# A change to a kernel

A Trainium2 kernel in Tile. Each change is traced through the code before it is run; then its result is given, and at the end why.

## The inputs

From the reference program:

~~~python
kernel_name = 'mk_adj_seq_d4_adj_256_b119c5'
~~~

The reference program's inputs, by name, type and shape:

~~~text
x: float32 [3327, 256]
adj: int32 [3327, 3327]
L0_gnn_Wt: float32 [64, 256]
L0_gnn_bt: float32 [64]
L0_gnn_Wa: float32 [1, 64]
L0_gnn_ba: float32 [1]
L0_gnn_Wp: float32 [256, 64]
L0_gnn_bp: float32 [256]
L0_gnn_gamma: float32 [256]
L0_gnn_beta: float32 [256]
L1_gnn_w_qkv: float32 [256, 768]
L1_gnn_w_proj: float32 [256, 256]
L1_gnn_b_proj: float32 [256]
L1_gnn_w1: float32 [256, 1024]
L1_gnn_b1: float32 [1024]
L1_gnn_w2: float32 [1024, 256]
L1_gnn_b2: float32 [256]
L1_gnn_g1: float32 [256]
L1_gnn_be1: float32 [256]
L1_gnn_g2: float32 [256]
L1_gnn_be2: float32 [256]
L2_gnn_w_qkv: float32 [256, 768]
L2_gnn_w_proj: float32 [256, 256]
L2_gnn_b_proj: float32 [256]
L2_gnn_w1: float32 [256, 1024]
L2_gnn_b1: float32 [1024]
L2_gnn_w2: float32 [1024, 256]
L2_gnn_b2: float32 [256]
L2_gnn_g1: float32 [256]
L2_gnn_be1: float32 [256]
L2_gnn_g2: float32 [256]
L2_gnn_be2: float32 [256]
L3_gnn_w_qkv: float32 [256, 768]
L3_gnn_w_proj: float32 [256, 256]
L3_gnn_b_proj: float32 [256]
L3_gnn_w1: float32 [256, 1024]
L3_gnn_b1: float32 [1024]
L3_gnn_w2: float32 [1024, 256]
L3_gnn_b2: float32 [256]
L3_gnn_g1: float32 [256]
L3_gnn_be1: float32 [256]
L3_gnn_g2: float32 [256]
L3_gnn_be2: float32 [256]
~~~

## The kernel

This version passes the check below. Parts that the changes do not touch are left out, as marked.

~~~python
from contextlib import ExitStack
import concourse.bass as bass
import concourse.tile as tile
from concourse import mybir
from concourse.masks import make_identity
from concourse._compat import with_exitstack
FP = mybir.dt.float32
BF = mybir.dt.bfloat16
I32 = mybir.dt.int32
AF = mybir.ActivationFunctionType
ALU = mybir.AluOpType
AX = mybir.AxisListType
PSUM = bass.MemoryType.PSUM
DRAM = bass.MemoryType.DRAM
P = 128
N = 3327
D = 256
HEADS = 8
HD = D // HEADS
FF = 1024
H0 = 64
LAYERS = (1, 2, 3)
EPS = 1e-5
NEG0 = -9000000000000000.0
DROP = -1e30
NONE_LEFT = -5e29
NB = (N + P - 1) // P
ROWS = [min(P, N - i * P) for i in range(NB)]
GROUPS = [list(range(g, min(g + 4, NB))) for g in range(0, NB, 4)]
# ... lines 30 to 37 stand in the diff
    ps_big = ctx.enter_context(tc.tile_pool(name="ps_big", bufs=2, space=PSUM))
    ps_tr = ctx.enter_context(tc.tile_pool(name="ps_tr", bufs=2, space=PSUM))
    ps_acc = ctx.enter_context(tc.tile_pool(name="ps_acc", bufs=2, space=PSUM))
    small = ctx.enter_context(tc.tile_pool(name="small", bufs=4))
    ident = const.tile([P, P], FP, name="ident")
    make_identity(nc, ident)
    ident_bf = const.tile([P, P], BF, name="ident_bf")
    nc.vector.tensor_copy(ident_bf, ident)
    ones = const.tile([P, P], FP, name="ones")
    nc.vector.memset(ones, 1.0)
    mhalf = const.tile([P, 4], FP, name="mhalf")
    nc.vector.memset(mhalf, -0.5)
    x_sb = const.tile([P, NB, D], FP, name="x_sb")
    nc.vector.memset(x_sb[96:P, NB - 1, :], 0.0)
    mask_dr = [dram.tile([ROWS[i], N], BF, name=f"mask{i}") for i in range(NB)]
    def rsigma(mv, n, name):
        r = small.tile([P, 4], FP, tag="rsig", name=f"rsig_{name}")
        nc.gpsimd.tensor_scalar(r[:, :n], mv[:, :n, 1], EPS, None, ALU.add)
        nc.gpsimd.tensor_tensor(r[:, :n], r[:, :n], mhalf[:, :n], ALU.pow)
        return r
    def moments(views, name):
        mv = small.tile([P, 4, 2], FP, tag="mv", name=f"mv_{name}")
        for j, v in enumerate(views):
            st = small.tile([P, 6], FP, tag="st", name=f"st_{name}_{j}")
            nc.vector.bn_stats(st, v)
            nc.vector.bn_aggr(mv[:, j, :], st)
        return mv, rsigma(mv, len(views), name)
    with tc.tile_pool(name="l0", bufs=1) as l0, tc.tile_pool(name="l0w", bufs=2) as l0w:
        wt_raw = l0.tile([H0, D], FP, name="wt_raw")
        nc.sync.dma_start(wt_raw, ins["L0_gnn_Wt"])
        wp_raw = l0.tile([P, 2, H0], FP, name="wp_raw")
        nc.sync.dma_start(wp_raw, ins["L0_gnn_Wp"].rearrange("(c p) h -> p c h", p=P))
        row = l0.tile([1, 3 * D + 2 * H0 + 1], FP, name="row")
        at = {}
        o = 0
        for name, n in (("gamma", D), ("beta", D), ("bp", D), ("bt", H0), ("Wa", H0), ("ba", 1)):
            src = ins[f"L0_gnn_{name}"]
            nc.sync.dma_start(row[:, o:o + n], src if len(src.shape) == 2 else src[None, :])
            at[name] = row[:, o:o + n]
            o += n
        for i in range(NB):
            nc.sync.dma_start(x_sb[:ROWS[i], i, :], ins["x"][i * P:i * P + ROWS[i], :])
        wtT = l0.tile([P, 2, H0], FP, name="wtT")
        wpT = l0.tile([H0, D], FP, name="wpT")
        pt = ps_tr.tile([P, TB, P], FP, tag="tr", name="pt_w")
        for c in range(2):
            nc.tensor.transpose(pt[:, c, :H0], wt_raw[:, c * P:(c + 1) * P], ident[:H0, :H0])
            nc.tensor.transpose(pt[:H0, 2 + c, :], wp_raw[:, c, :], ident)
        nc.vector.tensor_copy(wtT, pt[:, 0:2, :H0])
        nc.vector.tensor_copy(wpT.rearrange("h (c p) -> h c p", p=P), pt[:H0, 2:4, :])
        def over_partitions(name, n):
            t = l0.tile([P, n], FP, name=f"b_{name}")
            ps = ps_acc.tile([P, D], FP, tag="acc", name=f"pb_{name}")
            nc.tensor.matmul(ps[:, :n], ones[0:1, :], at[name], start=True, stop=True)
            nc.scalar.copy(t, ps[:, :n])
            return t
        gam_b = over_partitions("gamma", D)
        bet_b = over_partitions("beta", D)
        wa_b = over_partitions("Wa", H0)
        ba_b = over_partitions("ba", 1)
        h_sb = l0.tile([P, NB, H0 + 1], FP, name="h_sb")
        nc.vector.memset(h_sb, 1.0)
        for blocks in GROUPS:
            g = blocks[0]
            gr = sum(ROWS[i] for i in blocks)
            pb = ps_big.tile([P, 2, 512], FP, tag="big", name=f"px_{g}")
            for j, i in enumerate(blocks):
                for c in range(2):
                    nc.tensor.transpose(pb[:, c, j * P:j * P + ROWS[i]],
                                        x_sb[:ROWS[i], i, c * P:(c + 1) * P],
                                        ident[:ROWS[i], :ROWS[i]])
            xT = l0w.tile([P, 2, 512], FP, tag="xT", name=f"xT_{g}")
# ... lines 110 to 112 left out
                ps = ps_acc.tile([P, D], FP, tag="acc", name=f"ph_{i}")
# ... lines 114 to 116 left out
                nc.tensor.matmul(ps[:r, :H0], ones[0:1, :r], at["bt"], start=False, stop=True)
                nc.scalar.copy(h_sb[:r, i, :H0], ps[:r, :H0])
        ph = ps_acc.tile([P, D], FP, tag="acc", name="phsum")
# ... lines 120 to 123 left out
        hsum = l0.tile([P, H0], FP, name="hsum")
        nc.scalar.copy(hsum, ph[:, :H0])
        big = [P, NB, H0]
        t3 = l0.tile(big, FP, name="t3")
# ... lines 128 to 132 left out
        acc = l0.tile([P, NB, H0 + 1], FP, name="acc0")
# ... lines 134 to 136 left out
            a32 = l0w.tile([P, N], I32, tag="a32", name=f"a32_{i}")
            nc.sync.dma_start(a32[:r], ins["adj"][i * P:i * P + r, :])
            abf = l0w.tile([P, N], BF, tag="abf", name=f"abf_{i}")
# ... lines 140 to 143 left out
            pa = ps_acc.tile([P, D], FP, tag="acc", name=f"pa_{i}")
# ... lines 145 to 147 left out
                aT = l0w.tile([P, 8, P], FP, tag="aT", bufs=3, name=f"aT_{i}_{k0}")
# ... lines 149 to 160 left out
        def sv(name):
            return l0.tile([P, NB], FP, name=name)
        deg = acc[:, :, H0]
        non, ga, fa, m1, m0, tt = (sv(n) for n in ("non", "ga", "fa", "m1", "m0", "tt"))
# ... lines 165 to 173 left out
        mx = sv("mx")
# ... lines 175 to 186 left out
        nb = l0.tile(big, FP, name="nb")
# ... lines 188 to 195 left out
            nT = l0w.tile([H0, P], FP, tag="nT", name=f"nT_{i}")
            nc.scalar.copy(nT[:, :r], pt[:H0, 0, :r])
            ps = ps_acc.tile([P, D], FP, tag="acc", name=f"pp_{i}")
            nc.tensor.matmul(ps[:r], nT[:, :r], wpT, start=True, stop=False)
            nc.tensor.matmul(ps[:r], ones[0:1, :r], at["bp"], start=False, stop=True)
# ... lines 201 to 205 left out
    keep = ctx.enter_context(tc.tile_pool(name="keep", bufs=1))
    wts = ctx.enter_context(tc.tile_pool(name="wts", bufs=1))
    mkp = ctx.enter_context(tc.tile_pool(name="mkp", bufs=2))
    scp = ctx.enter_context(tc.tile_pool(name="scp", bufs=2))
    ptp = ctx.enter_context(tc.tile_pool(name="ptp", bufs=4))
    work = ctx.enter_context(tc.tile_pool(name="work", bufs=2))
# ... lines 212 to 216 left out
        def get(name):
            return ins[f"L{L}_gnn_{name}"]
        cols = work.tile([16, P], FP, tag="cols", name=f"cols_{L}")
# ... lines 220 to 228 left out
        pt = ps_tr.tile([P, TB, P], FP, tag="tr", name=f"ptc_{L}")
        nc.tensor.transpose(pt[:, 0, :16], cols, ident[:16, :16])
        pv = wts.tile([P, 16], FP, tag="pv", name=f"pv_{L}")
# ... lines 232 to 235 left out
    def norm_T(dst, src_ps, gain, shift, n):
        for c in range(2):
            nc.scalar.activation(dst[:, c, :n], src_ps[:, c, :n], AF.Identity,
                                 bias=shift[:, c:c + 1], scale=gain[:, c:c + 1])
# ... lines 240 to 242 left out
        gr = sum(ROWS[i] for i in blocks)
        mv, rs = moments([x_sb[:, i, :] for i in blocks], f"{L}_{g}")
        pb = ps_big.tile([P, 2, 512], FP, tag="big", name=f"pn_{L}_{g}")
        for j, i in enumerate(blocks):
            xn = work.tile([P, D], FP, tag="xn", name=f"xn_{L}_{i}")
# ... lines 248 to 252 left out
        hT = work.tile([P, 2, 512], FP, tag="hT", name=f"hT_{L}_{g}")
        norm_T(hT, pb, w["g1"], w["be1"], gr)
        for which, dst in ((0, qT), (1, kT)):
            pq = ps_big.tile([P, 2, 512], FP, tag="big", name=f"pq_{L}_{g}_{which}")
# ... lines 257 to 259 left out
                    nc.tensor.matmul(pq[:, m, :gr], w["w_qkv"][:, c, o:o + P], hT[:, c, :gr],
                                     start=(c == 0), stop=(c == 1))
# ... lines 262 to 267 left out
            pv = ps_acc.tile([P, D], FP, tag="acc", name=f"pv_{L}_{i}")
            for c in range(2):
                nc.tensor.matmul(pv[:r], hT[:, c, j * P:j * P + r], w["w_qkv"][:, c, 2 * D:],
                                 start=(c == 0), stop=(c == 1))
            nc.scalar.copy(v_sb[:r, i, :], pv[:r])
    class Block:
        def __init__(self, L, w, i):
            self.L, self.w, self.i, self.r = L, w, i, ROWS[i]
            self.id = f"{L}_{i}"
            self.S = {}
            self.mask = mkp.tile([P, N], BF, tag="mask", name=f"mask_{self.id}")
            nc.sync.dma_start(self.mask[:self.r], mask_dr[i])
            self.nmax = small.tile([P, HEADS], FP, tag="nmax", name=f"nmax_{self.id}")
            self.den = small.tile([P, HEADS], FP, tag="den", name=f"den_{self.id}")
# ... lines 282 to 284 left out
            S = self.S[h] = scp.tile([P, N], FP, tag="S", name=f"S_{self.id}_{h}")
            part = small.tile([P, len(SCH)], FP, tag="part", name=f"part_{self.id}_{h}")
            for n, (c0, cw) in enumerate(SCH):
                pb = ps_big.tile([P, 2, 512], FP, tag="big", name=f"ps_{self.id}_{h}_{n}")
# ... lines 289 to 305 left out
                self.acc = ps_acc.tile([P, D], FP, tag="acc", name=f"pav_{self.id}")
# ... lines 307 to 332 left out
        def project(self):
# ... lines 334 to 347 left out
            oT = work.tile([P, 2, P], FP, tag="oT", name=f"oT_{self.id}")
            nc.vector.tensor_copy(oT[:, :, :r], pt[:, 0:2, :r])
            ps = ps_acc.tile([P, D], FP, tag="acc", name=f"ppr_{self.id}")
            for c in range(2):
                nc.tensor.matmul(ps[:r], oT[:, c, :r], w["w_proj"][:, c, :],
                                 start=(c == 0), stop=False)
            nc.tensor.matmul(ps[:r], ones[0:1, :r], w["b_proj"], start=False, stop=True)
            xi = x_sb[:r, self.i, :]
            nc.vector.tensor_add(xi, xi, ps[:r])
        def norm(self):
            r = self.r
            xi = x_sb[:, self.i, :]
            mv, rs = moments([xi], f"f{self.id}")
            xn = work.tile([P, D], FP, tag="xn", name=f"xf_{self.id}")
            nc.vector.tensor_scalar(xn, xi, mv[:, 0, 0:1], rs[:, 0:1], ALU.subtract, ALU.mult)
            pt = ps_tr.tile([P, TB, P], FP, tag="tr", name=f"ptf_{self.id}")
            for c in range(2):
                nc.tensor.transpose(pt[:, c, :r], xn[:r, c * P:(c + 1) * P], ident[:r, :r])
            self.fT = work.tile([P, 2, P], FP, tag="fT", name=f"fT_{self.id}")
            norm_T(self.fT, pt, self.w["g2"], self.w["be2"], r)
        def up(self):
            r, w = self.r, self.w
            pb = ps_big.tile([P, 2, 512], FP, tag="big", name=f"pu_{self.id}")
            pb = pb.rearrange("p a (b c) -> p (a b) c", c=P)
            for f in range(FF // P):
                for c in range(2):
                    nc.tensor.matmul(pb[:, f, :r], w["w1"][:, c, f * P:(f + 1) * P],
                                     self.fT[:, c, :r], start=(c == 0), stop=(c == 1))
            self.gT = work.tile([P, FF // P, P], FP, tag="gT", name=f"gT_{self.id}")
            for f in range(FF // P):
                nc.scalar.activation(self.gT[:, f, :r], pb[:, f, :r], AF.Gelu_apprx_tanh,
                                     bias=w["b1"][:, f:f + 1])
        def down(self):
            r, w, i = self.r, self.w, self.i
            ps = ps_acc.tile([P, D], FP, tag="acc", name=f"pd_{self.id}")
            for f in range(FF // P):
                nc.tensor.matmul(ps[:r], self.gT[:, f, :r], w["w2"][:, f, :],
                                 start=(f == 0), stop=False)
            nc.tensor.matmul(ps[:r], ones[0:1, :r], w["b2"], start=False, stop=True)
            xi = x_sb[:r, i, :]
            nc.vector.tensor_add(xi, xi, ps[:r])
            if self.L == LAYERS[-1]:
                nc.sync.dma_start(out[i * P:i * P + r, :], xi)
    for L in LAYERS:
        w = load_weights(L)
        for blocks in GROUPS:
            qkv(L, w, blocks)
        late = []
        before = None
        for i in range(NB):
            b = Block(L, w, i)
            for h in range(HEADS):
                scores = b.scores(h)
                if before is not None:
                    pb, ph = before
                    next(scores)
                    next(scores)
                    for _ in pb.values(ph):
                        next(scores, None)
                    if late:
                        late.pop(0)()
                    if ph == HEADS - 1:
                        late = pb.rest()
                for _ in scores:
                    pass
                before = (b, h)
        b, h = before
        for _ in b.values(h):
# ... lines 416 to 421 stand in the diff
def kernel(**inputs):
    import numpy as _np
    import concourse.bacc as _bacc
    import concourse.tile as _tile
    from concourse import mybir as _mybir
    from concourse.bass_utils import run_bass_kernel_spmd as _run
    nc = _bacc.Bacc("TRN2", target_bir_lowering=False, num_devices=1)
    arrays, ins = {}, {}
    for name in _INS:
        a = _np.ascontiguousarray(inputs[name])
        arrays[f"in_{name}_dram"] = a
        ins[name] = nc.dram_tensor(f"in_{name}_dram", a.shape, _mybir.dt.from_np(a.dtype), kind="ExternalInput").ap()
    out = nc.dram_tensor("out_0_dram", (N, D), _mybir.dt.float32, kind="ExternalOutput").ap()
    with _tile.TileContext(nc) as tc:
        kernel_body(tc, ins, out)
    r = _run(nc, [arrays], core_ids=[0])
    return r.results[0]["out_0_dram"]
~~~

## The check

Each version is built for the chip and then run in the instruction-level simulator with its race detector on. The run must end, and the outputs must be finite and agree with the reference within bounds. A version can fail by a data race, a semaphore race, a deadlock, NaN or inf, wrong values, a read of memory that it has not written, or a refusal by the build. The simulator fills memory that was never written with NaN and refuses most reads of bytes that still belong to an earlier tile. Tile gives a tile its slot at its first write; tiles of one tag take their slots in the order in which the code first writes them, while other ready work may be reordered; a deadlock over slots is found when the kernel is built.

## Change 1, to the kernel above

~~~diff
--- before.py
+++ after.py
@@ -30,8 +30,20 @@
 SW = 1024
 SCH = [(c, min(SW, N - c)) for c in range(0, N, SW)]
 TB = 4
+U32 = mybir.dt.uint32
+CAPS = [40, 24, 22, 21, 20, 20, 19, 19, 18, 18, 17, 17, 17,
+        16, 16, 15, 15, 15, 14, 14, 13, 13, 12, 12, 11, 10]
+LMAX = CAPS[0]
+NSEG = 16
+SEG = NB * P // NSEG
+PADDED = NB * P
+KVW = {1: 528, 2: 512, 3: 512}
+T1W = 2 * D + LMAX
+GS = 4
+NBUF = 11
+CB = 2
 @with_exitstack
-def kernel_body(ctx: ExitStack, tc: tile.TileContext, ins, out: bass.AP):
+def general_path(ctx: ExitStack, tc: tile.TileContext, ins, out: bass.AP):
     nc = tc.nc
     const = ctx.enter_context(tc.tile_pool(name="const", bufs=1))
     dram = ctx.enter_context(tc.tile_pool(name="dram", bufs=1, space=DRAM))
@@ -416,6 +428,652 @@
             pass
         for f in b.rest():
             f()
+@with_exitstack
+def kernel_body(ctx: ExitStack, tc: tile.TileContext, ins, out: bass.AP):
+    nc = tc.nc
+    keep = ctx.enter_context(tc.tile_pool(name="s_keep", bufs=1))
+    dram = ctx.enter_context(tc.tile_pool(name="s_dram", bufs=1, space=DRAM))
+    flag = keep.tile([1, 1], I32, name="flag")
+    with ExitStack() as inner:
+        sparse_path(inner, tc, ins, out, dram, flag)
+    unfit = nc.values_load(flag[0:1, 0:1])
+    with tc.If(unfit > 0):
+        general_path(tc, ins, out)
+def sparse_path(ctx, tc, ins, out, dram, flag):
+    nc = tc.nc
+    const = ctx.enter_context(tc.tile_pool(name="s_const", bufs=1))
+    small = ctx.enter_context(tc.tile_pool(name="s_small", bufs=4))
+    ident = const.tile([P, P], FP, name="s_ident")
+    make_identity(nc, ident)
+    ident_bf = const.tile([P, P], BF, name="s_ident_bf")
+    nc.vector.tensor_copy(ident_bf, ident)
+    ones = const.tile([P, P], FP, name="s_ones")
+    nc.vector.memset(ones, 1.0)
+    ones_bf = const.tile([P, P], BF, name="s_ones_bf")
+    nc.vector.memset(ones_bf, 1.0)
+    perm = const.tile([P, NB], I32, name="perm")
+    rank = const.tile([P, NB], FP, name="rank")
+    t1 = dram.tile([PADDED, T1W], FP, name="t1")
+    kv = {1: dram.tile([PADDED + 1, KVW[1]], FP, name="kv1"),
+          2: dram.tile([PADDED, KVW[2]], FP, name="kv2"),
+          3: dram.tile([PADDED, KVW[3]], FP, name="kv3")}
+    def rsqrt(var, n, name):
+        ve, y, u, t = (small.tile([P, 4], FP, tag="rq" + k, name=f"rq{k}_{name}")[:, :n]
+                       for k in "vyut")
+        nc.vector.tensor_scalar(ve, var, EPS, None, ALU.add)
+        nc.vector.tensor_scalar(u.bitcast(I32), ve.bitcast(I32), 1, None, ALU.logical_shift_right)
+        nc.vector.tensor_scalar(y.bitcast(I32), u.bitcast(I32), -1.0, float(0x5f3759df),
+                                ALU.mult, ALU.add)
+        nc.vector.tensor_mul(u, y, y)
+        nc.vector.tensor_mul(u, u, ve)
+        nc.vector.scalar_tensor_tensor(t, u, -10.0 / 3.0, u, ALU.add, ALU.mult)
+        nc.vector.tensor_scalar(t, t, 0.375, 1.875, ALU.mult, ALU.add)
+        nc.vector.tensor_mul(y, y, t)
+        return y
+    def moments(views, name):
+        n = len(views)
+        mv = small.tile([P, 4, 2], FP, tag="mv", name=f"mv_{name}")
+        for j, v in enumerate(views):
+            st = small.tile([P, 6], FP, tag="st", name=f"st_{name}_{j}")
+            nc.vector.bn_stats(st, v)
+            nc.vector.bn_aggr(mv[:, j, :], st)
+        return mv, rsqrt(mv[:, :n, 1], n, name)
+    def norm_T(dst, views, gain, shift, pools, name):
+        ps, work = pools
+        n = len(views)
+        mv, rs = moments(views, name)
+        pb = ps(name)
+        for j, v in enumerate(views):
+            xn = work.tile([P, D], FP, tag="xn", name=f"xn_{name}_{j}")
+            nc.vector.tensor_scalar(xn, v, mv[:, j, 0:1], rs[:, j:j + 1],
+                                    ALU.subtract, ALU.mult)
+            for c in range(2):
+                nc.tensor.transpose(pb[:, c, j * P:(j + 1) * P], xn[:, c * P:(c + 1) * P], ident)
+        for c in range(2):
+            nc.scalar.activation(dst[:, c, :n * P], pb[:, c, :n * P], AF.Identity,
+                                 bias=shift[:, c:c + 1], scale=gain[:, c:c + 1])
+    def get(L, name):
+        return ins[f"L{L}_gnn_{name}"]
+    def gains(L, names, pool, ps, tag):
+        cols = pool.tile([16, P], FP, tag="cols" + tag, name=f"cols{tag}_{L}")
+        o, at = 0, {}
+        for name in names:
+            n = get(L, name).shape[0] // P
+            nc.sync.dma_start(cols[o:o + n, :], get(L, name).rearrange("(c p) -> c p", p=P))
+            at[name] = (o, n)
+            o += n
+        pt = ps(f"ptc{tag}_{L}")
+        nc.tensor.transpose(pt[:, 0, :o], cols[:o, :], ident[:o, :o])
+        pv = pool.tile([P, 16], FP, tag="pv" + tag, name=f"pv{tag}_{L}")
+        nc.scalar.copy(pv[:, :o], pt[:, 0, :o])
+        return {k: pv[:, a:a + n] for k, (a, n) in at.items()}
+    def load_qkv(L, pool, ps):
+        w = pool.tile([P, 2, 3 * D], FP, tag="w_qkv", name=f"s_w_qkv_{L}")
+        nc.sync.dma_start(w, get(L, "w_qkv").rearrange("(c p) n -> p c n", p=P))
+        return {"w_qkv": w, **gains(L, ("g1", "be1"), pool, ps, "a")}
+    with tc.tile_pool(name="a", bufs=1) as a, tc.tile_pool(name="aw", bufs=2) as aw, \
+            tc.tile_pool(name="a_ps", bufs=3, space=PSUM) as a_ps, \
+            tc.tile_pool(name="a_acc", bufs=1, space=PSUM) as a_acc:
+        def big(name):
+            return a_ps.tile([P, 2, 512], FP, tag="big", name=name)
+        seg_i = a.tile([P, SEG], I32, name="seg_i")
+        nc.gpsimd.iota(seg_i, pattern=[[1, SEG]], base=1, channel_multiplier=0)
+        seg1 = a.tile([P, SEG], BF, name="seg1")
+        nc.vector.tensor_copy(seg1, seg_i)
+        rows_i = a.tile([P, NB], I32, name="rows_i")
+        nc.gpsimd.iota(rows_i, pattern=[[P, NB]], base=0, channel_multiplier=1)
+        off_i = a.tile([P, NSEG, 8], I32, name="off_i")
+        nc.gpsimd.iota(off_i, pattern=[[SEG, NSEG], [0, 8]], base=0, channel_multiplier=0)
+        off = a.tile([P, NSEG, 8], FP, name="off")
+        nc.vector.tensor_copy(off, off_i)
+        tri_i = a.tile([P, P], I32, name="tri_i")
+        nc.gpsimd.iota(tri_i, pattern=[[1, P]], base=0, channel_multiplier=-1)
+        tri = a.tile([P, P], BF, name="tri")
+        nc.vector.tensor_scalar(tri, tri_i, 0.0, None, ALU.is_gt)
+        num_i = a.tile([P, P], I32, name="num_i")
+        nc.gpsimd.iota(num_i, pattern=[[1, P]], base=0, channel_multiplier=0)
+        num = a.tile([P, P], FP, name="num")
+        nc.vector.tensor_copy(num, num_i)
+        part_i = a.tile([P, 1], I32, name="part_i")
+        nc.gpsimd.iota(part_i, pattern=[[1, 1]], base=0, channel_multiplier=1)
+        part = a.tile([P, 1], FP, name="part")
+        nc.vector.tensor_copy(part, part_i)
+        x_sb = a.tile([P, NB, D], FP, name="s_x")
+        nc.vector.memset(x_sb[96:P, NB - 1, :], 0.0)
+        for i in range(NB):
+            nc.gpsimd.indirect_dma_start(
+                out=x_sb[:ROWS[i], i, :], out_offset=None, in_=ins["x"],
+                in_offset=bass.IndirectOffsetOnAxis(ap=rows_i[:ROWS[i], i:i + 1].bitcast(U32), axis=0))
+        wt_raw = a.tile([H0, D], FP, name="s_wt_raw")
+        nc.sync.dma_start(wt_raw, ins["L0_gnn_Wt"])
+        wp_raw = a.tile([P, 2, H0], FP, name="s_wp_raw")
+        nc.sync.dma_start(wp_raw, ins["L0_gnn_Wp"].rearrange("(c p) h -> p c h", p=P))
+        nrow = 3 * D + 2 * H0 + 1
+        row = a.tile([1, nrow], FP, name="s_row")
+        o = 0
+        for name, n in (("gamma", D), ("beta", D), ("bp", D), ("bt", H0), ("Wa", H0), ("ba", 1)):
+            src = ins[f"L0_gnn_{name}"]
+            nc.sync.dma_start(row[:, o:o + n], src if len(src.shape) == 2 else src[None, :])
+            o += n
+        zero = a.tile([1, KVW[1]], FP, name="zero")
+        nc.vector.memset(zero, 0.0)
+        nc.vector.memset(zero[:, 2 * D:2 * D + 1], float(N))
+        nc.scalar.dma_start(kv[1][0:1, :], zero)
+        cnt = a.tile([P, NB], FP, name="cnt")
+        deg = a.tile([P, NB], FP, name="deg")
+        nc.vector.memset(deg, 0.0)
+        OH = a.tile([P, NB, LMAX + 1], BF, name="OH")
+        before = a.tile([P, LMAX + 1], FP, name="before")
+        nc.vector.memset(before, 0.0)
+        class Group:
+            pass
+        def adjacency(gr, j):
+            i = gr.blocks[j]
+            r = ROWS[i]
+            a32 = aw.tile([P, N], I32, tag="a32", bufs=3, name=f"s_a32_{i}")
+            for p0, p1 in (((0, P),) if r == P else ((0, r // 16 * 16), (r // 16 * 16, r))):
+                nc.sync.dma_start(a32[p0:p1], ins["adj"][i * P + p0:i * P + p1, :])
+            abf = aw.tile([P, PADDED], BF, tag="abf", name=f"s_abf_{i}")
+            nc.gpsimd.memset(abf[:, N:], 0.0)
+            if r < P:
+                nc.gpsimd.memset(abf[96:P, :], 0.0)
+            nc.scalar.sign(abf[:r, :N], a32[:r])
+            v = aw.tile([P, NSEG, SEG], BF, tag="v", name=f"s_v_{i}")
+            (nc.vector if i < 4 else nc.gpsimd).tensor_mul(
+                v, abf.rearrange("p (s c) -> p s c", c=SEG),
+                seg1[:, None, :].to_broadcast([P, NSEG, SEG]))
+            for k0 in range(0, NB, 16):
+                ks = list(range(k0, min(k0 + 16, NB)))
+                pt = a_ps.tile([P, 16, P], BF, tag="big", name=f"s_ptb_{i}_{k0}")
+                for m, k in enumerate(ks):
+                    nc.tensor.transpose(pt[:, m, :], abf[:, k * P:(k + 1) * P], ident_bf)
+                nc.scalar.copy(gr.aT[:, k0:k0 + len(ks), j * P:(j + 1) * P], pt[:, :len(ks), :])
+            cand = aw.tile([P, NSEG, 8], FP, tag="cand", name=f"cand_{i}")
+            for s in range(NSEG):
+                nc.vector.max(out=cand[:, s, :], in_=v[:, s, :])
+            tmp = aw.tile([P, NSEG, 8], FP, tag="ctmp", name=f"ctmp_{i}")
+            nc.vector.scalar_tensor_tensor(tmp, cand, 0.0, off, ALU.is_gt, ALU.mult)
+            nc.vector.tensor_add(cand, cand, tmp)
+            c2 = cand.rearrange("p a b -> p (a b)")
+            for k in range(0, LMAX, 8):
+                top = gr.lists[:, j, k:k + 8]
+                nc.vector.max(out=top, in_=c2)
+                if k + 8 < LMAX:
+                    nc.vector.match_replace(out=c2, in_to_replace=top, in_values=c2, imm_value=0.0)
+        def setup():
+            wtT = a.tile([P, 2, H0], FP, name="s_wtT")
+            S.wpT = a.tile([H0, D], FP, name="s_wpT")
+            pt = big("s_pt_w")
+            for c in range(2):
+                nc.tensor.transpose(pt[:, 0, c * P:c * P + H0], wt_raw[:, c * P:(c + 1) * P],
+                                    ident[:H0, :H0])
+                nc.tensor.transpose(pt[:H0, 1, c * P:(c + 1) * P], wp_raw[:, c, :], ident)
+            nc.vector.tensor_copy(
+                wtT, pt[:, 0, :2 * P].rearrange("p (c h) -> p c h", c=2)[:, :, :H0])
+            nc.vector.tensor_copy(S.wpT, pt[:H0, 1, :D])
+            brow = a.tile([P, nrow], FP, name="s_brow")
+            pb = big("s_pb_row")
+            pbf = pb.rearrange("p a b -> p (a b)")
+            for c0 in range(0, nrow, 512):
+                cw = min(512, nrow - c0)
+                nc.tensor.matmul(pbf[:, c0:c0 + cw], ones[0:1, :], row[:, c0:c0 + cw],
+                                 start=True, stop=True)
+            nc.scalar.copy(brow, pbf[:, :nrow])
+            S.gam_b, S.bet_b, S.bp_b = (brow[:, k * D:(k + 1) * D] for k in range(3))
+            bt_b = brow[:, 3 * D:3 * D + H0]
+            wa_b = brow[:, 3 * D + H0:3 * D + 2 * H0]
+            ba_b = brow[:, nrow - 1:nrow]
+            h_sb = aw.tile([P, NB, H0], FP, tag="abf", name="s_h")
+            nc.vector.memset(h_sb[96:P, NB - 1, :], 0.0)
+            for g, blocks in enumerate(GROUPS):
+                gr = len(blocks) * P
+                pb = big(f"s_px_{g}")
+                for j, i in enumerate(blocks):
+                    for c in range(2):
+                        nc.tensor.transpose(pb[:, c, j * P:(j + 1) * P],
+                                            x_sb[:, i, c * P:(c + 1) * P], ident)
+                xT = aw.tile([P, 2, 512], FP, tag="hT", name=f"s_xT_{g}")
+                nc.vector.tensor_copy(xT[:, :, :gr], pb[:, :, :gr])
+                ph = big(f"s_ph_{g}")
+                for j, i in enumerate(blocks):
+                    for c in range(2):
+                        nc.tensor.matmul(ph[:, 0, j * H0:(j + 1) * H0], xT[:, c, j * P:(j + 1) * P],
+                                         wtT[:, c, :], start=(c == 0), stop=(c == 1))
+                for j, i in enumerate(blocks):
+                    r = ROWS[i]
+                    nc.vector.tensor_add(h_sb[:r, i, :], ph[:r, 0, j * H0:(j + 1) * H0], bt_b[:r])
+            hs = S.hs = a.tile([P, NB, 3 * H0 + 1], BF, name="s_hs")
+            nc.vector.memset(hs[:, :, 3 * H0:], 1.0)
+            rest = aw.tile([P, NB, H0], FP, tag="v", name="s_h_rest")
+            nc.vector.tensor_copy(hs[:, :, :H0], h_sb)
+            nc.vector.tensor_sub(rest, h_sb, hs[:, :, :H0])
+            nc.vector.tensor_copy(hs[:, :, H0:2 * H0], rest)
+            nc.vector.tensor_sub(rest, rest, hs[:, :, H0:2 * H0])
+            nc.vector.tensor_copy(hs[:, :, 2 * H0:3 * H0], rest)
+            S.fold = a.tile([P, H0], FP, name="s_fold")
+            nc.vector.tensor_copy(S.fold, ident[:, :H0])
+            nc.vector.tensor_add(S.fold, S.fold, ident[:, H0:])
+            ph = big("s_phsum")
+            for i in range(NB):
+                r = ROWS[i]
+                nc.tensor.matmul(ph[:, 0, :H0], ones[:r, :], h_sb[:r, i, :],
+                                 start=(i == 0), stop=(i == NB - 1))
+            S.hsum = a.tile([P, H0], FP, name="s_hsum")
+            nc.scalar.copy(S.hsum, ph[:, 0, :H0])
+            nc.vector.tensor_mul(rest, h_sb, wa_b[:, None, :].to_broadcast([P, NB, H0]))
+            s = S.s = a.tile([P, NB], FP, name="s_s")
+            nc.vector.tensor_reduce(s, rest, AX.X, ALU.add)
+            nc.vector.tensor_scalar(s, s, ba_b, None, ALU.add)
+            nc.vector.scalar_tensor_tensor(s, s, 0.2, s, ALU.mult, ALU.max)
+        def sums(gr):
+            g, blocks, w = gr.g, gr.blocks, len(gr.blocks) * P
+            pa = a_acc.tile([P, 512], FP, tag="av", name=f"s_pa_{g}")
+            pc = a_acc.tile([P, 512], FP, tag="den", name=f"s_pc_{g}")
+            for k in range(NB):
+                r = ROWS[k]
+                nc.tensor.matmul(pa[:, :w], S.hs[:r, k, :P], gr.aT[:r, k, :w],
+                                 start=(k == 0), stop=(k == NB - 1))
+                nc.tensor.matmul(pc[:H0 + 1, :w], S.hs[:r, k, P:], gr.aT[:r, k, :w],
+                                 start=(k == 0), stop=(k == NB - 1))
+            sa = aw.tile([P, 512], FP, tag="sa", bufs=1, name=f"s_sa_{g}")
+            sc = aw.tile([H0 + 1, 512], FP, tag="sc", bufs=1, name=f"s_sc_{g}")
+            nc.scalar.copy(sa[:, :w], pa[:, :w])
+            nc.scalar.copy(sc[:, :w], pc[:H0 + 1, :w])
+            pb = big(f"s_pback_{g}").rearrange("p a (b d) -> p (a b) d", d=2 * P)
+            gr.acc = aw.tile([P, 4, H0 + 1], FP, tag="acc", name=f"s_acc_{g}")
+            for j, i in enumerate(blocks):
+                nc.tensor.matmul(pb[:, j, :H0 + 1], sc[:, j * P:(j + 1) * P],
+                                 ident[:H0 + 1, :H0 + 1], start=True, stop=False)
+                nc.tensor.matmul(pb[:, j, :H0], sa[:, j * P:(j + 1) * P], S.fold,
+                                 start=False, stop=True)
+            nc.scalar.copy(gr.acc[:, :len(blocks), :], pb[:, :len(blocks), :H0 + 1])
+        def order_in(gr):
+            g, b0, n = gr.g, gr.blocks[0], len(gr.blocks)
+            full = aw.tile([P, 4, LMAX], FP, tag="full", bufs=1, name=f"full_{g}")
+            nc.vector.tensor_scalar(full[:, :n], gr.lists[:, :n], 0.0, None, ALU.is_gt)
+            nc.vector.tensor_reduce(cnt[:, b0:b0 + n], full[:, :n], AX.X, ALU.add)
+            nd = LMAX + 1
+            nc.vector.tensor_tensor(OH[:, b0:b0 + n, :],
+                                    num[:, None, :nd].to_broadcast([P, n, nd]),
+                                    cnt[:, b0:b0 + n, None].to_broadcast([P, n, nd]), ALU.is_equal)
+            pr = big(f"pr_{g}")
+            for j in range(n):
+                nc.tensor.matmul(pr[:, 0, j * nd:(j + 1) * nd], tri, OH[:, b0 + j, :],
+                                 start=True, stop=True)
+                nc.tensor.matmul(pr[:, 1, j * nd:(j + 1) * nd], ones_bf, OH[:, b0 + j, :],
+                                 start=True, stop=True)
+            t = aw.tile([P, 4, nd], FP, tag="place", name=f"place_{g}")
+            for j in range(n):
+                nc.vector.tensor_add(t[:, j, :], before, pr[:, 0, j * nd:(j + 1) * nd])
+                nc.vector.tensor_add(before, before, pr[:, 1, j * nd:(j + 1) * nd])
+            nc.vector.tensor_mul(t[:, :n], t[:, :n], OH[:, b0:b0 + n, :])
+            nc.vector.tensor_reduce(rank[:, b0:b0 + n], t[:, :n], AX.X, ALU.add)
+        def finish(gr):
+            g, blocks, acc = gr.g, gr.blocks, gr.acc
+            n = len(blocks)
+            def sv(name):
+                t = aw.tile([P, 4], FP, tag="s_" + name, bufs=1, name=f"s_{name}_{g}")
+                return t[:, :n]
+            sg = S.s[:, blocks[0]:blocks[0] + n]
+            dg = acc[:, :n, H0]
+            nc.vector.tensor_copy(deg[:, blocks[0]:blocks[0] + n], dg)
+            non, ga, fa, m1, m0, tt, mx, z = (
+                sv(k) for k in ("non", "ga", "fa", "m1", "m0", "tt", "mx", "z"))
+            nc.vector.tensor_scalar(non, dg, -1.0, float(N), ALU.mult, ALU.add)
+            nc.vector.tensor_scalar(ga, dg, 0.0, None, ALU.is_gt)
+            nc.vector.tensor_scalar(fa, non, 0.0, None, ALU.is_gt)
+            nc.vector.tensor_scalar(tt, ga, -NEG0, NEG0, ALU.mult, ALU.add)
+            nc.vector.tensor_mul(m1, sg, ga)
+            nc.vector.tensor_add(m1, m1, tt)
+            nc.vector.tensor_scalar(tt, fa, -1.0, 1.0, ALU.mult, ALU.add)
+            nc.vector.tensor_mul(m0, sg, tt)
+            nc.vector.scalar_tensor_tensor(m0, fa, NEG0, m0, ALU.mult, ALU.add)
+            nc.vector.tensor_max(mx, m1, m0)
+            nc.vector.tensor_sub(m1, m1, mx)
+            nc.vector.tensor_sub(m0, m0, mx)
+            nc.scalar.activation(m1, m1, AF.Exp)
+            nc.scalar.activation(m0, m0, AF.Exp)
+            nc.vector.tensor_mul(z, dg, m1)
+            nc.vector.tensor_mul(tt, non, m0)
+            nc.vector.tensor_add(z, z, tt)
+            nc.vector.reciprocal(z, z)
+            nc.vector.tensor_mul(m1, m1, z)
+            nc.vector.tensor_mul(m0, m0, z)
+            shape = [P, n, H0]
+            nb = aw.tile([P, 4, H0], FP, tag="nb", name=f"s_nb_{g}")[:, :n]
+            t3 = aw.tile([P, 4, H0], FP, tag="t3", bufs=1, name=f"s_t3_{g}")[:, :n]
+            nc.vector.tensor_sub(t3, S.hsum[:, None, :].to_broadcast(shape), acc[:, :n, :H0])
+            nc.vector.tensor_mul(t3, t3, m0[:, :, None].to_broadcast(shape))
+            nc.vector.tensor_mul(nb, acc[:, :n, :H0], m1[:, :, None].to_broadcast(shape))
+            nc.vector.tensor_add(nb, nb, t3)
+            pt = big(f"s_ptn_{g}")
+            for j in range(n):
+                nc.tensor.transpose(pt[:H0, 0, j * P:(j + 1) * P], nb[:, j, :], ident)
+            nT = aw.tile([H0, 512], FP, tag="nT", bufs=1, name=f"s_nT_{g}")
+            nc.scalar.copy(nT[:, :n * P], pt[:H0, 0, :n * P])
+            ps = big(f"s_pp_{g}").rearrange("p a (b d) -> p (a b) d", d=D)
+            for j in range(n):
+                nc.tensor.matmul(ps[:, j, :], nT[:, j * P:(j + 1) * P], S.wpT,
+                                 start=True, stop=True)
+            xg = x_sb[:, blocks[0]:blocks[0] + n, :]
+            nc.vector.tensor_add(xg, xg, ps[:, :n, :])
+            nc.vector.tensor_add(xg, xg, S.bp_b[:, None, :].to_broadcast([P, n, D]))
+            mv, rs = moments([x_sb[:, i, :] for i in blocks], f"l0_{g}")
+            for j, i in enumerate(blocks):
+                xi = x_sb[:, i, :]
+                nc.vector.scalar_tensor_tensor(xi, xi, mv[:, j, 0:1], S.gam_b, ALU.subtract, ALU.mult)
+                nc.vector.scalar_tensor_tensor(xi, xi, rs[:, j:j + 1], S.bet_b, ALU.mult, ALU.add)
+        def qkv_1(gr):
+            g, blocks = gr.g, gr.blocks
+            n = len(blocks)
+            hT = aw.tile([P, 2, 512], FP, tag="hT", name=f"s_hT_{g}")
+            norm_T(hT, [x_sb[:, i, :] for i in blocks], S.w1["g1"], S.w1["be1"],
+                   (lambda nm: big("s_pn_" + nm), aw), f"q1_{g}")
+            for j, i in enumerate(blocks):
+                pq = big(f"s_pq_{i}")
+                for c in range(2):
+                    nc.tensor.matmul(pq[:, 0, :], hT[:, c, j * P:(j + 1) * P],
+                                     S.w1["w_qkv"][:, c, D:], start=(c == 0), stop=(c == 1))
+                for c in range(2):
+                    nc.tensor.matmul(pq[:, 1, :D], hT[:, c, j * P:(j + 1) * P],
+                                     S.w1["w_qkv"][:, c, :D], start=(c == 0), stop=(c == 1))
+                nc.scalar.mul(gr.ql[:, j, :D], pq[:, 1, :D], HD ** -0.5)
+                kvr = aw.tile([P, 2 * D], FP, tag="kvr", name=f"s_kvr_{i}")
+                nc.vector.tensor_copy(kvr, pq[:, 0, :])
+                nc.scalar.dma_start(kv[1][1 + i * P:1 + (i + 1) * P, :2 * D], kvr)
+            nc.vector.tensor_copy(gr.ql[:, :n, D:].bitcast(I32), gr.lists[:, :n, :])
+            b0 = blocks[0] * P
+            rows = t1[b0:b0 + n * P, :].rearrange("(b p) c -> p b c", p=P)
+            nc.scalar.dma_start(rows[:, :, :D], x_sb[:, blocks[0]:blocks[0] + n, :])
+            nc.scalar.dma_start(rows[:, :, D:], gr.ql[:, :n, :])
+        class S:
+            pass
+        def rest_of(gr):
+            finish(gr)
+            qkv_1(gr)
+        last = None
+        for g, blocks in enumerate(GROUPS):
+            gr = Group()
+            gr.g, gr.blocks = g, blocks
+            gr.aT = aw.tile([P, NB, 512], BF, tag="aT", bufs=1, name=f"s_aT_{g}")
+            gr.lists = aw.tile([P, 4, LMAX], FP, tag="lists", name=f"lists_{g}")
+            gr.ql = aw.tile([P, 4, D + LMAX], FP, tag="ql", name=f"ql_{g}")
+            for j in range(len(blocks)):
+                adjacency(gr, j)
+                if j == 1 and last is not None:
+                    rest_of(last)
+            if g == 0:
+                S.w1 = load_qkv(1, a, lambda nm: big("s_" + nm))
+                setup()
+            order_in(gr)
+            sums(gr)
+            last = gr
+        nd = LMAX + 1
+        more = [a.tile([P, nd + 32], FP, name=f"more{k}") for k in range(2)]
+        for m in more:
+            nc.vector.memset(m, 0.0)
+        nc.vector.tensor_copy(more[0][:, :nd - 1], before[:, 1:])
+        cur = 0
+        for sh in (1, 2, 4, 8, 16, 32):
+            nc.vector.tensor_add(more[1 - cur][:, :nd], more[cur][:, :nd],
+                                 more[cur][:, sh:sh + nd])
+            cur = 1 - cur
+        more = more[cur][:, :nd]
+        t = aw.tile([P, NB, nd], FP, tag="v", name="t_more")
+        nc.vector.tensor_mul(t, OH, more[:, None, :].to_broadcast([P, NB, nd]))
+        r2 = a.tile([P, NB], FP, name="r2")
+        nc.vector.tensor_reduce(r2, t, AX.X, ALU.add)
+        nc.vector.tensor_add(rank, rank, r2)
+        nc.scalar.dma_start(
+            kv[1][1:, 2 * D:2 * D + 1].rearrange("(b p) c -> p b c", p=P), rank[:, :, None])
+        hib = aw.tile([P, NB, NB], BF, tag="abf", name="hib")
+        lim = a.tile([P, NB], FP, name="lim")
+        nc.vector.tensor_scalar(lim, num[:, :NB], 1.0, float(P), ALU.add, ALU.mult)
+        rank_b = rank[:, :, None].to_broadcast([P, NB, NB])
+        nc.vector.tensor_tensor(hib, rank_b, lim[:, None, :].to_broadcast([P, NB, NB]), ALU.is_ge)
+        hi = a.tile([P, NB], FP, name="hi")
+        nc.vector.tensor_reduce(hi, hib, AX.X, ALU.add)
+        lo = a.tile([P, NB], FP, name="lo")
+        nc.vector.scalar_tensor_tensor(lo, hi, -float(P), rank, ALU.mult, ALU.add)
+        oh_lo = aw.tile([P, NB, P], BF, tag="v", name="oh_lo")
+        nc.vector.tensor_tensor(oh_lo, num[:, None, :].to_broadcast([P, NB, P]),
+                                lo[:, :, None].to_broadcast([P, NB, P]), ALU.is_equal)
+        ids = aw.tile([P, NB, 2, NB], BF, tag="abf", name="ids")
+        nc.vector.tensor_tensor(hib, num[:, None, :NB].to_broadcast([P, NB, NB]),
+                                hi[:, :, None].to_broadcast([P, NB, NB]), ALU.is_equal)
+        nc.vector.tensor_mul(ids[:, :, 0, :], hib, num[:, :NB, None].to_broadcast([P, NB, NB]))
+        nc.vector.tensor_scalar(ids[:, :, 1, :], hib, part, None, ALU.mult)
+        pp = big("pp_perm")
+        for i in range(NB):
+            nc.tensor.matmul(pp[:, 0, :2 * NB], oh_lo[:, i, :],
+                             ids[:, i, :, :].rearrange("p a b -> p (a b)"),
+                             start=(i == 0), stop=(i == NB - 1))
+        pf = a.tile([P, 2 * NB], FP, name="pf")
+        nc.vector.tensor_copy(pf, pp[:, 0, :2 * NB])
+        nc.vector.scalar_tensor_tensor(pf[:, :NB], pf[:, :NB], float(P), pf[:, NB:],
+                                       ALU.mult, ALU.add)
+        nc.vector.tensor_copy(perm, pf[:, :NB])
+        rest_of(last)
+        bad = a.tile([P, NB], FP, name="bad")
+        nc.vector.tensor_tensor(bad, deg, cnt, ALU.not_equal)
+        worst = a.tile([P, 1 + nd], FP, name="worst")
+        nc.vector.memset(worst, 0.0)
+        nc.vector.tensor_reduce(worst[:, 0:1], bad, AX.X, ALU.add)
+        first = [min([b for b in range(NB) if CAPS[b] <= d], default=NB) for d in range(nd)]
+        top = a.tile([1, nd], FP, name="top")
+        d = 0
+        while d < nd:
+            e = d
+            while e < nd and first[e] == first[d]:
+                e += 1
+            nc.vector.memset(top[:, d:e], float(P * first[d]))
+            d = e
+        nc.vector.tensor_tensor(worst[0:1, 1:], more[0:1, :], top, ALU.is_gt)
+        nc.vector.tensor_scalar(worst[0:1, 1:2], before[0:1, 0:1], 1.0, None, ALU.is_gt)
+        pw = big("pw_flag")
+        nc.tensor.matmul(pw[:, 0, :1 + nd], ones, worst, start=True, stop=True)
+        total = a.tile([1, 1], FP, name="total")
+        nc.vector.tensor_reduce(total, pw[0:1, 0, :1 + nd], AX.X, ALU.add)
+        nc.vector.tensor_scalar(total, total, 0.0, None, ALU.is_gt)
+        nc.vector.tensor_copy(flag, total)
+    big1 = ctx.enter_context(tc.tile_pool(name="b1", bufs=1))
+    wts = ctx.enter_context(tc.tile_pool(name="b_wts", bufs=1))
+    ring = ctx.enter_context(tc.tile_pool(name="b_ring", bufs=NBUF))
+    work = ctx.enter_context(tc.tile_pool(name="b_work", bufs=2))
+    one = ctx.enter_context(tc.tile_pool(name="b_one", bufs=1))
+    ps_o = ctx.enter_context(tc.tile_pool(name="b_ps_o", bufs=2, space=PSUM))
+    ps_t = ctx.enter_context(tc.tile_pool(name="b_ps_t", bufs=2, space=PSUM))
+    ps_b = ctx.enter_context(tc.tile_pool(name="b_ps_b", bufs=2, space=PSUM))
+    t2 = big1.tile([P, NB, T1W], FP, name="t2")
+    pad = big1.tile([P, NB, LMAX], FP, name="pad")
+    def one_bank(name):
+        return ps_t.tile([P, 2, 256], FP, tag="t", name=name)
+    def two_banks(name):
+        return ps_b.tile([P, 4, 256], FP, tag="b", name=name)
+    def load_rest(L):
+        w = gains(L, ("g2", "be2", "b1"), wts, one_bank, "b")
+        for name, c, n in (("w_proj", 2, D), ("w1", 2, FF), ("w2", 8, D)):
+            w[name] = wts.tile([P, c, n], FP, tag=name, name=f"s_{name}_{L}")
+            nc.sync.dma_start(w[name], get(L, name).rearrange("(c p) n -> p c n", p=P))
+        w["row"] = wts.tile([1, 2 * D], FP, tag="row", name=f"s_row_{L}")
+        for k, name in enumerate(("b_proj", "b2")):
+            nc.sync.dma_start(w["row"][:, k * D:(k + 1) * D], get(L, name)[None, :])
+        return w
+    def gather_rows(b):
+        nc.gpsimd.indirect_dma_start(
+            out=t2[:, b, :], out_offset=None, in_=t1,
+            in_offset=bass.IndirectOffsetOnAxis(ap=perm[:, b:b + 1].bitcast(U32), axis=0))
+    class Layer:
+        def __init__(self, L, w, nxt):
+            self.L, self.w, self.nxt = L, w, nxt
+            self.groups = [(b, s) for b in range(NB) for s in range(0, CAPS[b], GS)]
+            self.issued = 0
+            self.tiles = {}
+            self.rows = 0
+            self.bg = []
+        def issue(self):
+            if self.issued == len(self.groups):
+                return
+            L, W = self.L, KVW[self.L]
+            b, s0 = self.groups[self.issued]
+            self.issued += 1
+            while L == 1 and self.rows < min(NB, b + 3):
+                gather_rows(self.rows)
+                self.rows += 1
+            n = min(GS, CAPS[b] - s0)
+            t = ring.tile([P, GS * KVW[1]], FP, tag="kv", name=f"kv_{L}_{b}_{s0}")
+            t = t[:, :GS * W].rearrange("p (s c) -> p s c", c=W)
+            for s in range(n):
+                k = 2 * D + s0 + s
+                nc.gpsimd.indirect_dma_start(
+                    out=t[:, s, :], out_offset=None, in_=kv[L],
+                    in_offset=bass.IndirectOffsetOnAxis(ap=t2[:, b, k:k + 1].bitcast(U32), axis=0))
+            self.tiles[b, s0] = t
+        def scores(self, b, s0):
+            L, S = self.L, CAPS[b]
+            n = min(GS, S - s0)
+            t = self.tiles[b, s0]
+            if s0 == 0:
+                self.sc = work.tile([P, LMAX, HEADS], FP, tag="sc", name=f"sc_{L}_{b}")
+                if L == 1:
+                    nc.vector.tensor_scalar(pad[:, b, :S],
+                                            t2[:, b, 2 * D:2 * D + S].bitcast(I32),
+                                            0.0, DROP, ALU.is_equal, ALU.mult)
+            k = t[:, :n, :D]
+            nc.vector.tensor_mul(k, k, t2[:, b, None, D:2 * D].to_broadcast([P, n, D]))
+            nc.vector.tensor_reduce(self.sc[:, s0:s0 + n, :],
+                                    k.rearrange("p s (h d) -> p s h d", d=HD), AX.X, ALU.add)
+            if L == 1:
+                nc.scalar.copy(t2[:, b, 2 * D + s0:2 * D + s0 + n].bitcast(I32), t[:, :n, 2 * D])
+        def softmax(self, b):
+            L, S = self.L, CAPS[b]
+            sc = self.sc[:, :S, :]
+            nc.vector.tensor_add(sc, sc, pad[:, b, :S, None].to_broadcast([P, S, HEADS]))
+            mx = small.tile([P, HEADS], FP, tag="mx", name=f"mx_{L}_{b}")
+            nc.vector.tensor_reduce(mx, sc.rearrange("p s h -> p h s"), AX.X, ALU.max)
+            nc.vector.tensor_sub(sc, sc, mx[:, None, :].to_broadcast([P, S, HEADS]))
+            nc.scalar.activation(sc, sc, AF.Exp)
+        def values(self, b, s0):
+            L, S = self.L, CAPS[b]
+            n = min(GS, S - s0)
+            t = self.tiles.pop((b, s0))
+            if s0 == 0:
+                self.po = ps_o.tile([P, 512], FP, tag="o", name=f"po_{L}_{b}")
+            v = t[:, :n, D:2 * D].rearrange("p s (h d) -> p s h d", d=HD)
+            nc.vector.tensor_mul(v, v, self.sc[:, s0:s0 + n, :, None].to_broadcast([P, n, HEADS, HD]))
+            for s in range(n):
+                nc.tensor.matmul(self.po[:, :D], ident, t[:, s, D:2 * D],
+                                 start=(s0 + s == 0), stop=(s0 + s == S - 1))
+            self.issue()
+        def mean(self, b):
+            L, S = self.L, CAPS[b]
+            den = small.tile([P, HEADS], FP, tag="den", name=f"den_{L}_{b}")
+            nc.vector.tensor_reduce(den, self.sc[:, :S, :].rearrange("p s h -> p h s"),
+                                    AX.X, ALU.add)
+            nc.vector.reciprocal(den, den)
+            o = work.tile([P, D], FP, tag="o", name=f"o_{L}_{b}")
+            nc.vector.tensor_mul(o.rearrange("p (h d) -> p h d", d=HD),
+                                 self.po[:, :D].rearrange("p (h d) -> p h d", d=HD),
+                                 den[:, :, None].to_broadcast([P, HEADS, HD]))
+            self.bg.append(lambda: self.turn(b, o))
+        def turn(self, b, o):
+            pt = one_bank(f"pto_{self.L}_{b}")
+            for c in range(2):
+                nc.tensor.transpose(pt[:, c, :P], o[:, c * P:(c + 1) * P], ident)
+            oT = work.tile([P, 2, P], FP, tag="oT", name=f"oT_{self.L}_{b}")
+            nc.scalar.copy(oT, pt[:, :, :P])
+            self.bg.insert(0, lambda: self.project(b, oT))
+        def project(self, b, oT):
+            w = self.w
+            ps = one_bank(f"ppr_{self.L}_{b}")
+            nc.tensor.matmul(ps[:, 0, :], ones[0:1, :], w["row"][:, :D], start=True, stop=False)
+            for c in range(2):
+                nc.tensor.matmul(ps[:, 0, :], oT[:, c, :], w["w_proj"][:, c, :],
+                                 start=False, stop=(c == 1))
+            x = t2[:, b, :D]
+            nc.vector.tensor_add(x, x, ps[:, 0, :])
+            if b % CB == CB - 1:
+                self.bg[0:0] = self.chunk(b - CB + 1)
+        def chunk(self, b0):
+            L, w, nxt = self.L, self.w, self.nxt
+            blocks = list(range(b0, b0 + CB))
+            n = CB * P
+            views = [t2[:, b, :D] for b in blocks]
+            c = {}
+            def norm():
+                c["hT"] = work.tile([P, 2, n], FP, tag="hT", name=f"s_fT_{L}_{b0}")
+                norm_T(c["hT"], views, w["g2"], w["be2"], (one_bank, work), f"f{L}_{b0}")
+            def up(f0):
+                if f0 == 0:
+                    c["gT"] = one.tile([P, FF // P, n], FP, tag="gT", name=f"s_gT_{L}_{b0}")
+                pb = two_banks(f"pu_{L}_{b0}_{f0}")
+                for k in range(4):
+                    f = f0 + k
+                    for e in range(2):
+                        nc.tensor.matmul(pb[:, k, :], w["w1"][:, e, f * P:(f + 1) * P],
+                                         c["hT"][:, e, :], start=(e == 0), stop=(e == 1))
+                for k in range(4):
+                    f = f0 + k
+                    nc.scalar.activation(c["gT"][:, f, :], pb[:, k, :], AF.Gelu_apprx_tanh,
+                                         bias=w["b1"][:, f:f + 1])
+            def down(j):
+                ps = one_bank(f"pd_{L}_{b0}_{j}")
+                nc.tensor.matmul(ps[:, 0, :], ones[0:1, :], w["row"][:, D:], start=True, stop=False)
+                for f in range(FF // P):
+                    nc.tensor.matmul(ps[:, 0, :], c["gT"][:, f, j * P:(j + 1) * P], w["w2"][:, f, :],
+                                     start=False, stop=(f == FF // P - 1))
+                nc.vector.tensor_add(views[j], views[j], ps[:, 0, :])
+            def norm_next():
+                c["nT"] = work.tile([P, 2, n], FP, tag="hT", name=f"s_nT_{L}_{b0}")
+                norm_T(c["nT"], views, nxt["g1"], nxt["be1"], (one_bank, work), f"n{L}_{b0}")
+            def qkv(j):
+                b = blocks[j]
+                pq = two_banks(f"pq_{L}_{b}").rearrange("p a b -> p (a b)")
+                for c0, c1, o in ((0, 2 * D, D), (2 * D, 3 * D, 0)):
+                    for e in range(2):
+                        nc.tensor.matmul(pq[:, c0:c1], c["nT"][:, e, j * P:(j + 1) * P],
+                                         nxt["w_qkv"][:, e, o:o + c1 - c0],
+                                         start=(e == 0), stop=(e == 1))
+                kvr = work.tile([P, 2 * D], FP, tag="kvr", name=f"kvr_{L}_{b}")
+                nc.scalar.copy(kvr, pq[:, :2 * D])
+                nc.scalar.mul(t2[:, b, D:2 * D], pq[:, 2 * D:3 * D], HD ** -0.5)
+                nc.scalar.dma_start(kv[L + 1][b * P:(b + 1) * P, :], kvr)
+            def store(j):
+                b = blocks[j]
+                r = ROWS[b]
+                nc.gpsimd.indirect_dma_start(
+                    out=out, in_=t2[:r, b, :D], in_offset=None,
+                    out_offset=bass.IndirectOffsetOnAxis(ap=perm[:r, b:b + 1].bitcast(U32), axis=0))
+            nop = [lambda: None] * 2
+            steps = [norm, lambda: up(0), lambda: up(4), lambda: down(0), lambda: down(1)]
+            if nxt is not None:
+                steps += [norm_next, lambda: qkv(0), lambda: qkv(1)]
+            else:
+                steps += nop + [lambda: store(0)] + nop + [lambda: store(1)]
+            return steps
+        def run(self):
+            for _ in range(NBUF):
+                self.issue()
+            for b in range(NB):
+                starts = list(range(0, CAPS[b], GS))
+                steps = [lambda s=s: self.scores(b, s) for s in starts]
+                steps.append(lambda: self.softmax(b))
+                steps.append(None)
+                steps += [lambda s=s: self.values(b, s) for s in starts]
+                steps.append(lambda: self.mean(b))
+                for k, f in enumerate(steps):
+                    if f is not None:
+                        f()
+                    if self.bg:
+                        self.bg.pop(0)()
+            while self.bg:
+                self.bg.pop(0)()
+    w = load_rest(1)
+    for L in LAYERS:
+        nxt = load_qkv(L + 1, wts, one_bank) if L < LAYERS[-1] else None
+        Layer(L, w, nxt).run()
+        if nxt is not None:
+            w = load_rest(L + 1)
 _L0 = ["Wt", "bt", "Wa", "ba", "Wp", "bp", "gamma", "beta"]
 _LN = ["w_qkv", "w_proj", "b_proj", "w1", "b1", "w2", "b2", "g1", "be1", "g2", "be2"]
 _INS = ["x", "adj"] + [f"L0_gnn_{n}" for n in _L0] + [f"L{i}_gnn_{n}" for i in (1, 2, 3) for n in _LN]
~~~

### Trace

1. The hunks, in the diff's order.
 - Constants: `CAPS`, `LMAX`=40, `NSEG`=16, `SEG`=26*128/16=208, `PADDED`=3328, `KVW`, `T1W`=552, `GS`=4, `NBUF`=11, `CB`=2.
 - The old body becomes `general_path`, its lines unchanged.
 - New `kernel_body`: pools `s_keep` and `s_dram`, tile `flag`, `values_load`, `tc.If`.
 - New `sparse_path`, first stage: pools `a`, `aw`, `a_ps` (3 x 2 banks), `a_acc` (tags `av`, `den`). It writes DRAM `t1` and `kv[1]`, plus `perm`, `rank`, `flag`.
 - Second stage: `b1`, `b_wts`, `b_ring`, `b_work`, `b_one` and three PSUM pools, with `Layer` gathering from `kv[L]`.

2. PSUM. Stage one holds 3 x 4096 B plus two 2048 B tiles, which is 6+2=8 banks. Stage two holds 2+2+4=8 banks. The `a*` pools close before the `b*` pools open, and `inner` closes before the `If`. Both fit.

3. SBUF, second stage, in bytes per partition.
 - `ring` is 11 x 4*528*4 = 92928. `t2` is 26*552*4 = 57408. `pad` is 4160.
 - `wts` is 6144+2048+8192+8192+2048 plus 512+64+512+64 = 27776.
 - `work` is 2 x (1280+1024+1024+2048+1024+2048) = 16896. `gT` is 8192.
 - `s_const` is 1792, `s_small` 8*32*4 = 1024, `flag` 32.
 - The total is 210208. The Trainium skill's SBUF page leaves about 208 KiB, so about 2,600 B remain.

4. SBUF, first stage. `a` comes to about 65200, of which `s_x` is 26624, `s_hs` 10048 and `w_qkv` 6144. `aw` comes to about 133900: `a32` 39936, `aT` 26624, `abf` and `v` 13312 each, `ql` 9472, the rest small. With the constants that is about 202000, which fits by some 11 KB. `general_path` gains only the 32 B of `flag`; its full total needs lines that are left out.

5. Neighbour lists. `seg1` holds 1..208, exact in BF16. `nc.vector.max` keeps 8 values per segment and `off` adds 208*s, so an entry is column+1 and 0 means empty. Five rounds of `max`/`match_replace` fill columns 0..39. A row that loses an entry makes `deg` differ from `cnt`, which raises `flag`. For block 25, r=127: `nc.gpsimd.memset(abf[96:P, :], 0.0)` fills partition 127, and `abf[:, N:]` fills column 3327, before the transposes read them.

6. Sums over neighbours. `hs` is three BF16 pieces of h plus a one: 193 columns, split 128 and 65. `pa` and `pc` lie in different banks, so their interleaved groups do not clear each other's bits. In `pb`, j=0 and j=1 share a bank: does the start of j=1 damage j=0? The `start=False` product of j=0 is issued before the start of j=1, and the bits alone are cleared, so finished data stays. Column 64 gets no `stop=True`; the Trainium skill's PSUM page says that flag has no observable effect on hardware.

7. Ranks. `tri` counts earlier nodes of equal degree, and `more` is a suffix sum. The six shifts read up to 32+41=73 columns, exactly the tile width, and its tail is zeroed. `cur` flips six times back to 0. The padded node has degree 0 and is last, so its rank is 3327; a real node of degree 0 makes `before[0:1, 0:1]` exceed 1 and raises `flag`. `perm` is rebuilt from one-hot products with values up to 127, exact in BF16. The test with `top` sends an unfitting degree sequence to the general path.

8. Slots in stage one. `aT` has bufs=1: group g+1 writes it only after `sums(g)`, which stands earlier. `lists` has bufs=2: group g is last read in `rest_of(g)` during group g+1, before g+2 begins. `hib` and `ids` take the two `abf` slots together; `oh_lo` and `t_more` take the two of `v`. No third tile waits on either pair.

9. Who writes what the gathers read? `t1` columns 0..255 come from `x_sb`, and 256..551 from `ql`, whose 256 q columns and 40 list columns are both written. `kv[2]` and `kv[3]` are 512 wide, filled by `kvr`. `kv[1]` is 528 wide: row 0 is filled by `zero`, but rows 1..3328 get columns 0..511 from `kvr` and column 512 from `rank`. Columns 513..527 of those rows are never written. Does `in_=kv[L]` read them? Yes: `t[:, s, :]` is 528 wide in layer 1, so the gather copies poisoned padding. Compute then reads `t[:, :n, :D]`, `t[:, s, D:2 * D]` and `t[:, :n, 2 * D]`, never 513 and up. The NaN therefore reaches no arithmetic. Whether a copying DMA alone is objected to is not settled by the printed lines.

10. Index reuse. In layer 1, entry 0 fetches row 0, and column+1 fetches row 1+column, as `kv[1][1 + i * P:...]` was laid out. `scores(b, 0)` writes `pad` from the zero test before the first `nc.scalar.copy` replaces indices by ranks. The copy overwrites only columns s0..s0+n, whose gather is already issued. A pad entry becomes 3327 from row 0's column 512, in bounds of 3328 rows.

11. Finite values. A padded neighbour gets DROP, so its exponential is 0 for a real node. The padded node has DROP everywhere; subtracting the maximum gives 0, exponential 1 and `den`=S, with finite rows. In `rsqrt`, the integer seed is off by about 3.4%, and the cubic correction (1.875, -1.25, 0.375) leaves about 1e-4. Large integers pass through fp32 with relative error near 1e-7, harmless to a seed.

12. Ring. Block 0 has 10 groups, and 11 are issued at the start. Each `values` reads its tile and then calls `issue`, so 11 remain outstanding; block 1 begins with issued=21 of which 10 are spent, and its 6 are present. No gather needs a slot whose reader stands later.

13. Background queue. Is `o` (bufs=2) held too long? The tightest blocks have 3 groups, hence 9 steps. After `mean` of an odd block, `turn` pops at once; the next block pops `project` and 8 chunk steps. In layer 3 the chunk has 11 steps, so 3 spill; the following block pops those, then `turn` and `project`, before its own `mean`. At most two `o` tiles live. `qkv(j)` overwrites q in `t2` after all `scores` of that block.

14. Weights and stores. `load_qkv(3)` stands after layer 1's run, so the single `w_qkv` slot is free. `up` closes each group before the next start in its bank. `store` uses `perm[:r]`, and slot 127 of block 25, the padded node, is excluded; every destination row is named once.

15. Conditional path. `flag` is written from `total` before `values_load`. A zero leaves the sparse output; a one runs the earlier body, which rewrites `out`. Some tile names recur between the paths (`oT_1_0`, `den_1_0`); nothing printed makes names a key across pools.

16. Weighing. Slots, banks, ranks and masking all close. The riskiest access is the 528-wide gather over unwritten padding, and it closes for values because the last column read is `t[:, :n, 2 * D]`. A complaint about that read (G) is the leading residual risk, then a build refusal, with about 2,600 B of SBUF spare. The forecast is a pass.

Verdict before the run: it passes the check (chance of passing: 69 in 100).

### Result

The version produced NaN or inf.

~~~text
NonfiniteError: kv1_81 has 1920 nan elements, 2.840909090909091% of the runs that the gather moves
~~~

## Trying a fix

Step 9 of the trace found it. `kv1` rows 1..3328 lack columns 513..527; one gather of 128 rows moves 128*528=67584 elements, of which 128*15=1920 are NaN, the printed 2.8409%. The write of column 512 must also fill those 15, so every byte gathered is written.

~~~diff
--- before.py
+++ after.py
@@ -825,6 +825,9 @@
         nc.vector.tensor_reduce(r2, t, AX.X, ALU.add)
         nc.vector.tensor_add(rank, rank, r2)
+        rank_row = a.tile([P, NB, KVW[1] - 2 * D], FP, name="rank_row")
+        nc.vector.memset(rank_row, 0.0)
+        nc.vector.tensor_copy(rank_row[:, :, 0], rank)
         nc.scalar.dma_start(
-            kv[1][1:, 2 * D:2 * D + 1].rearrange("(b p) c -> p b c", p=P), rank[:, :, None])
+            kv[1][1:, 2 * D:].rearrange("(b p) c -> p b c", p=P), rank_row)
         hib = aw.tile([P, NB, NB], BF, tag="abf", name="hib")
         lim = a.tile([P, NB], FP, name="lim")
~~~

Row 0 is whole from `zero`; rows 1..3328 get columns 0..511 from `kvr` and 512..527 from `rank_row`, so all 528 gathered columns are finite. `t1`, `kv2` and `kv3` are already written in full. The new tile costs 26*16*4=1664 bytes per partition against about 11 KB spare in stage one. The row pitch stays the same. The remaining risk is a fault in the layers, hidden until now by the stopped gather. Chance of passing: 84 in 100.

The patched version passed the check.

The run confirms the cure: columns 513..527 now have a writer, and no second fault shows, though the patched version was not run on a chip. "The write of column 512 must also fill those 15" is too strong: a separate store of the 15 columns would also supply them. The patch gives up 1664 bytes per partition in stage one and makes the rank store wait for a memset and a copy. Row width and gathers stay.

## Why change 1 failed

The deciding rule is the check's: memory that was never written holds NaN. The run's message shows that the elements a gather moves are tested even if no arithmetic uses them. The printed lines of the kernel before the change have no indirect gather; `kv[1]` and its whole-row gather came with change 1.

A chip would not be harmed by the failing version's padding: layer 1 reads only `t[:, :n, :D]`, `t[:, s, D:2 * D]`, `t[:, :n, D:2 * D]` and `t[:, :n, 2 * D]`, so columns 513 to 527 are copied and dropped (not run on a chip). The patch therefore mends no wrong result that a chip would give: the values computed stay the same, and the zeros in those columns only satisfy the check.

The trace in hindsight. Step 9 reached the exact place, then let the matter go because the NaN "reaches no arithmetic", and said that an objection to the copy "is not settled by the printed lines". The stated check already fails a version for a read of memory that it has not written, and says that such memory holds NaN. A gather with `in_=kv[L]` is a read, so the printed widths, 528 moved against 513 written, were enough to forecast a failure.

Step 16 repeated the error: it said the access "closes for values" and ranked the objection as residual. Whether the run would report NaN or a read of unwritten memory was harder to tell beforehand than the failure itself.

The recounted totals hold: 210208 bytes in the second stage and 8 PSUM banks in each stage.

To carry over. When a DRAM row is padded wider than its payload and a gather moves whole rows, add up the columns each writer covers against the width moved. Under this check an unwritten column fails at the gather, even if no later instruction uses it.
